# A change to a kernel

A Trainium2 kernel in raw Bass. Each change is traced through the code before it is run; then its result is given, and at the end why.

## The inputs

From the reference program:

~~~python
kernel_name = 'mk_decoder_postln_d2_seqx_r8_8a0f2f'
~~~

The reference program's inputs, by name, type and shape:

~~~text
x: float32 [16, 64, 256]
ctx_2048: float32 [16, 64, 256]
mask_BxS2_ik0: int32 [16, 64]
L0_attn_Wq: float32 [256, 256]
L0_attn_Wk: float32 [64, 256]
L0_attn_Wv: float32 [64, 256]
L0_attn_memory: float32 [64, 64]
L0_attn_memory_norm: float32 [64, 1]
L0_attn_memory_weight: float32 [1]
L0_xattn_Wq: float32 [64, 64]
L0_xattn_bq: float32 [64]
L0_xattn_Wk: float32 [64, 64]
L0_xattn_bk: float32 [64]
L0_xattn_Wv: float32 [64, 64]
L0_xattn_bv: float32 [64]
L0_xattn_Wo: float32 [64, 64]
L0_xattn_bo: float32 [64]
L0_ffn_rw1: float32 [256, 128]
L0_ffn_rw2: float32 [128, 8]
L0_ffn_w1: float32 [8, 256, 1024]
L0_ffn_b1: float32 [8, 1024]
L0_ffn_w2: float32 [8, 1024, 256]
L0_ffn_b2: float32 [8, 256]
L1_attn_Wq: float32 [256, 256]
L1_attn_Wk: float32 [256, 256]
L1_attn_Wv: float32 [256, 256]
L1_attn_Wo: float32 [256, 256]
L1_attn_Wb: float32 [256, 16]
L1_xattn_Wq: float32 [256, 256]
L1_xattn_bq: float32 [256]
L1_xattn_Wk: float32 [256, 256]
L1_xattn_bk: float32 [256]
L1_xattn_Wv: float32 [256, 256]
L1_xattn_bv: float32 [256]
L1_xattn_Wo: float32 [256, 256]
L1_xattn_bo: float32 [256]
L1_xattn_ln_gamma: float32 [256]
L1_xattn_ln_beta: float32 [256]
L1_xattn_residual_scale: float32 []
L1_ffn_gate_weight: float32 [64, 256]
L1_ffn_inv_mapping: int32 [8, 8]
L1_ffn_mask_up_W: float32 [8, 256, 8]
L1_ffn_gate_W: float32 [8, 176, 256]
L1_ffn_gate_qa: float32 [8, 8, 8, 256]
L1_ffn_gate_qb: float32 [8, 8, 176, 8]
L1_ffn_gate_scale: float32 [8, 176]
L1_ffn_up_W: float32 [8, 176, 256]
L1_ffn_up_qa: float32 [8, 8, 8, 256]
L1_ffn_up_qb: float32 [8, 8, 176, 8]
L1_ffn_up_scale: float32 [8, 176]
L1_ffn_down_W: float32 [8, 256, 176]
L1_ffn_down_qa: float32 [8, 8, 8, 176]
L1_ffn_down_qb: float32 [8, 8, 256, 8]
L1_ffn_down_scale: float32 [8, 256]
L1_ffn_sh_gate_W: float32 [352, 256]
L1_ffn_sh_up_W: float32 [352, 256]
L1_ffn_sh_down_W: float32 [256, 352]
~~~

## The kernel

This version passes the check below. Parts that the changes do not touch are left out, as marked.

~~~python
from contextlib import ExitStack
import numpy as np
import concourse.bass as bass
from concourse import mybir
F32 = mybir.dt.float32
F16 = mybir.dt.float16
BF16 = mybir.dt.bfloat16
I32 = mybir.dt.int32
ALU = mybir.AluOpType
ACT = mybir.ActivationFunctionType
AX = mybir.AxisListType
P = 128
B, S, D = 16, 64, 256
NT = B * S // P
KC = D // P
# ... lines 16 to 25 left out
CH, CHUNKS = 16, 4
# ... lines 27 to 31 left out
PACKS = {
    "consts": [("ident", P, (P,)), ("ones", P, (P,)), ("headmask0", P, (H0 // 2,)), ("headmask1", P, (8,)),
# ... lines 34 to 37 left out
               ("before", P, (P,)), ("full_tiles", P, (NT,)), ("tile_no", P, (ROW_TILES,))],
# ... lines 39 to 58 left out
    for name, rows, shape in parts:
# ... lines 60 to 67 left out
    def __init__(self, sem, base=0, before=None):
        self.sem, self.n, self.base, self.before = sem, base, base, before
    def by(self, instruction):
        instruction.then_inc(self.sem, 1)
        self.n += 1
        return self.n
# ... lines 74 to 93 left out
def wide(ap, axis, n):
    v = ap.unsqueeze(axis)
    shape = list(v.shape)
    shape[axis] = n
    return v.to_broadcast(shape)
def build(nc, a):
    ctx = ExitStack()
    with ctx:
# ... lines 102 to 104 left out
        def again(name, old, total):
            renamed.append((name, Signal(old.sem, total, old)))
            return renamed[-1][1]
        ARENA, BEYOND = 48000, 5200
        arena = Arena(ctx.enter_context(nc.sbuf_tensor("arena", [P, ARENA + BEYOND], F32)), ARENA)
        psum = ctx.enter_context(nc.psum_tensor("psum", [P, 8 * BANK], F32))
        def bank(i, n=1):
            return psum[:, i * BANK:(i + n) * BANK]
# ... lines 113 to 190 left out
        bx_ps, ptx_ready, pvx_done, onx_ready, otx_ps, otx_sb, ontx_ps, ontx_sb, yx_ps, yx_read = (
            signal(n) for n in ("bx_ps", "ptx_ready", "pvx_done", "onx_ready", "otx_ps", "otx_sb", "ontx_ps", "ontx_sb",
                                "yx_ps", "yx_read"))
# ... lines 194 to 200 left out
        both = arena.take(E0, NT + 2)
# ... lines 202 to 205 left out
        earlier = arena.take(E0, NT + 2)
# ... lines 207 to 252 left out
        r1_ps, r1_sb, lg_ps, p_exp, p_sub = (
            signal(n) for n in ("r1_ps", "r1_sb", "lg_ps", "p_exp", "p_sub"))
        marks_ready, cnt_ps, wc_ready, wct_ps, wct_sb = (
            signal(n) for n in ("marks_ready", "cnt_ps", "wc_ready", "wct_ps", "wct_sb"))
        b1_gelu, ce_ps, b1_spread, ceb_sb, const_read = (
            signal(n) for n in ("b1_gelu", "ce_ps", "b1_spread", "ceb_sb", "const_read"))
# ... lines 259 to 283 left out
        ti1, nd1 = arena.take(2, CH, CHUNKS * CH), arena.take(CH, CHUNKS * CH)
# ... lines 285 to 288 left out
        kbt1 = [arena.take(B, CHUNKS, 32), ctok.rearrange("p j d -> p (j d)").rearrange("p (b c i) -> p b c i", c=CHUNKS, i=32)]
# ... lines 290 to 305 left out
        na1 = arena.take(CHUNKS, B * KC, P)
        sq1 = kw1 = na1[:, CHUNKS - 1, B * KC - 4:, :].rearrange("p u x -> p (u x)").rearrange("p (a d) -> p a d", a=2)
        end1_at = arena.at
        arena.at = na1_at
        tst1, rm1 = arena.take(B * KC, CHUNKS * CH), arena.take(4, BANK)
# ... lines 311 to 322 left out
        flat_xt = xt.rearrange("p k n -> p (k n)")
        turns1 = [[kp1[:, e, k, 0:2 * D] for k in range(KC)] for e in range(2)]
# ... lines 325 to 331 stand in the diff
         ot1_sb, y1_ps, y1_read, blank1) = (signal(n) for n in (
             "pj1_ps", "pj1_sb", "ss_part", "ss_ready", "ss_std", "bz_exp", "turned1", "tr1_ps", "ft_sb",
# ... lines 334 to 344 left out
        na_dve = again("na_dve", otx_ps, B)
        nd1_ps = again("nd1_ps", r1_ps, 2)
        nd1_sb = again("nd1_sb", r1_sb, 2)
# ... lines 348 to 353 stand in the diff
        unit_pool = again("unit_pool", p_sub, 1)
        rest_ps = again("rest_ps", wct_ps, 1)
        rm1_ready = again("rm1_ready", wct_sb, 4)
        solve_ps = again("solve_ps", cnt_ps, 2)
        xv_act = again("xv_act", ce_ps, 1)
        raw_sb = again("raw_sb", ceb_sb, 1)
# ... lines 360 to 372 left out
        GROUPS, W_ORDER = 4, [*range(NT, 2 * NT), *range(NT)]
        UNITS = B * KC // GROUPS
        SOLVES = CHUNKS * GROUPS
        def invert1(engine, do, step, g):
            inv = ti1[:, g, :, :].rearrange("p j (c i) -> p j c i", c=CHUNKS)
# ... lines 378 to 388 stand in the diff
                                        op=ALU.add), ti1_ready[g] if j == CH - 2 else step)
        GROUP_ORDER = (2, 3, 0, 1)
        def group_units(t, q):
            return xv1.rearrange("p (s m q) x -> p s m q x", s=GROUPS, q=4)[:, GROUP_ORDER[t % GROUPS], :, q, :]
# ... lines 393 to 518 left out
        def _(sp):
# ... lines 520 to 535 left out
            sp.dma_start(a["rows"].rearrange("(j p) d -> p j d", p=P), x).then_inc(rows_out.sem, 16)
# ... lines 537 to 570 left out
            units = xv1.rearrange("p (j i k) x -> p j i (k x)", j=NT, i=2)
            for i in range(2):
                for n in range(CHUNKS):
                    at = S * i + CH * n
                    sp.dma_start(units[32 * n:32 * n + CH, :, i, :], vz1[at:at + CH, :, 0:D]).then_inc(xv1_in.sem, 16)
            for part, (first, end) in enumerate(((0, CH), (CH, KC * B - 4))):
                sp.wait_ge(na_act.sem, na_act.base + end // 2)
                sp.wait_ge(na_dve.sem, na_dve.base + end // 2)
                for chunk in range(1, CHUNKS):
                    rows = slice(32 * chunk, 32 * chunk + CH)
                    sp.dma_start(na1[rows, 0, first:end, :], na1[rows, chunk, first:end, :]).then_inc(gather_dma.sem, 16)
                sp.wait_ge(gather_dma.sem, gather_dma.base + 48 * (part + 1))
            for g in (1, 0):
                mine = a["inverse"][g * P:(g + 1) * P]
                sp.wait_ge(ti1_ready[g].sem, 1)
# ... lines 586 to 592 stand in the diff
            sp.dma_start(w_x1, a["w_xattn1"]).then_inc(loaded["w_xattn1"].sem, 16)
            sp.wait_ge(solve_ps.sem, solve_ps.base + SOLVES)
            sp.dma_start(k5.rearrange("p k n -> p (k n)"), a["kept"][0]).then_inc(k5_in.sem, 16)
# ... lines 596 to 636 left out
        def _(pool):
            def do(instruction, s=pool_step):
                pool.wait_ge(s.sem, s.by(instruction))
# ... lines 640 to 672 left out
            do(last, b1_spread)
# ... lines 674 to 705 left out
            pool.tensor_copy(ident1, c["ident"])
# ... lines 707 to 715 left out
            for m in range(CH):
                pool.memset(ti1.rearrange("p g j (c i) -> p g j c i", c=CHUNKS)[:, :, m, :, m], 1.0)
            do(pool.tensor_copy(spread1[0:32, :].rearrange("p (h i) -> p h i", i=CH), wide(c["ident"][0:32, 0:CH], 1, 8)))
            do(pool.tensor_copy(in_order1.rearrange("p (c i) -> p c i", i=CH),
# ... lines 720 to 738 stand in the diff
                do(pool.tensor_tensor(out=sm, in0=raw1(W_ORDER[n]).rearrange("p (h t) -> p h t", t=S),
                                      in1=wide(mx1[:, n % 2, :], 2, S), op=ALU.subtract), sm_pool)
            pool.wait_ge(rest_ps.sem, rest_ps.base + 2 * 3 * GROUPS)
# ... lines 742 to 745 left out
            pool.wait_ge(solve_ps.sem, solve_ps.base + SOLVES)
# ... lines 747 to 754 left out
            for i in range(4):
# ... lines 756 to 759 left out
                for r in range(2):
                    rows = slice(64 * r, 64 * r + 64)
# ... lines 762 to 772 left out
            for n in range(STEPS):
# ... lines 774 to 776 left out
                cols = slice(half * BANK, (half + 1) * BANK)
                for i, (kind, rows) in enumerate((("g", slice(0, P)), ("silu", slice(64, 64 + TAIL)))):
# ... lines 779 to 782 left out
        def _(pe):
            ident = c["ident"]
            def keep_clock(count, spare, eye=ident):
                for _ in range(count):
                    pe.matmul(bank(spare), eye, wide(eye, 1, BANK // P), start=True, stop=True)
            def turn_x(use, tiles=range(NT)):
                for j in tiles:
# ... lines 790 to 793 left out
                    for k in range(KC):
                        last = pe.transpose(bank(t % 2)[:, k * P:(k + 1) * P], x[:, j, k * P:(k + 1) * P], ident)
# ... lines 796 to 834 left out
            def replicate(u):
# ... lines 836 to 839 left out
                for g in range(2):
                    for i, w in enumerate((c["rep"], c["rep_turned"])):
                        for p in range(2):
                            rows = slice(64 * p, 64 * p + 64)
                            last = pe.matmul(replicated(u, p)[:, g * D:(g + 1) * D], w[rows, g, :], qr[rows, u % 2, i, :],
                                             start=(i == 0), stop=(i == 1), tile_position=(64 * p, 0), skip_group_check=True)
# ... lines 846 to 859 left out
            def scores0(b):
# ... lines 861 to 863 left out
                for pair in range(2):
                    for r in range(2):
                        for e in range(2):
                            rows = slice(64 * e + 32 * r, 64 * e + 32 * r + 32)
                            last = pe.matmul(bank(2 * (b % 2) + r)[64 * e:64 * e + 64, pair * D:(pair + 1) * D],
                                             q0[rows, pair, b * S:(b + 1) * S],
                                             kb0[rows, b, :, :].rearrange("p h t -> p (h t)"), start=True, stop=True,
                                             tile_position=(64 * e + 32 * r, 64 * e), skip_group_check=True)
                s0_ps.by(last)
            def memory0(j):
                if j >= 4 and j % 2 == 0:
                    pe.wait_ge(mem_read.sem, j - 2)
                for pair in range(2):
                    for e in range(2):
                        rows = slice(64 * e, 64 * e + 64)
                        at = (j % 2) * 130 + pair * 65
                        last = pe.matmul(bank(2 + 4 * (j // 2 % 2) + e)[:, at:at + 65], sig0[rows, pair, j * P:(j + 1) * P],
                                         a0["mem"][rows, :], start=True, stop=True, tile_position=(64 * e, 0),
                                         skip_group_check=True)
                mem_ps.by(last)
            def turn_scores0(b):
# ... lines 885 to 887 left out
                for r in range(2):
                    for pair in range(2):
                        for n in range(2):
                            at = (2 * r + pair) * D + n * P
                            to = (2 * r + n) * D + pair * P
                            last = pe.transpose(bank(4, 2)[:, to:to + P], sm0[:, b % 2, at:at + P], ident)
                t0_ps.by(last)
            def values0(b):
# ... lines 896 to 900 left out
                for q in range(4):
                    last = pe.matmul(bank(6)[32 * q:32 * q + 32, (b % 2) * D:(b % 2 + 1) * D], vb0[:, b, q, :],
                                     pt0[:, b % 2, q, :], start=True, stop=True, tile_position=(0, 32 * q),
                                     skip_group_check=True)
                o0_ps.by(last)
            def turn_out0(j):
# ... lines 907 to 909 left out
                for g in range(NQ):
                    last = pe.transpose(bank(7)[:, g * P:(g + 1) * P], ov0[:, j % 2, g, :], ident)
# ... lines 912 to 954 left out
            keep_clock(4, 3)
            def head_rows(h):
                return 32 * (h % 4), 32 * (h % 4) + 32, h // 4
            def first_scores_x(u, tc):
                b, h = divmod(u, HX)
# ... lines 960 to 974 left out
            def keys_by_queries(b, h, n, sc):
                r0, r1, g = head_rows(h)
                pe.matmul(bank(2 + 2 * (n % 2) + h % 2)[:, sc * D:(sc + 1) * D],
                          stack["k"][r0:r1, b, g, sc * P:(sc + 1) * P], stack["q"][r0:r1, b, g, :],
                          start=(sc == 0), stop=False, tile_position=(r0, 0), skip_group_check=True)
            def less_max(b, h, n):
                r0, _, _ = head_rows(h)
                return pe.matmul(bank(2 + 2 * (n % 2) + h % 2), selm[r0:r0 + 32, h, :],
                                 wide(nmtx[r0:r0 + 32, b % 2, :], 1, 2), start=False, stop=True,
                                 tile_position=(r0, 0), skip_group_check=True)
            def pair_x(n):
                b, p = divmod(n, PAIRS)
# ... lines 987 to 1015 left out
            def turn_out_x(b):
# ... lines 1017 to 1019 left out
                for tc in range(2):
                    last = pe.transpose(bank(7)[:, tc * P:(tc + 1) * P], otx[:, b % 2, tc * P:(tc + 1) * P], ident)
                otx_ps.by(last)
            def turn_back_x(b):
                pe.wait_ge(onx_ready.sem, b + 1)
                for tc in range(2):
                    last = pe.transpose(bank(7)[0:S, D + tc * P:D + (tc + 1) * P], onx[:, b % 2, tc, :], ident)
# ... lines 1027 to 1030 left out
            for u in range(NT, 2 * NT + 1):
                if u < 2 * NT:
                    project(u)
                if u == NT + 1:
                    keep_clock(1, 3)
                if u > NT:
                    replicate(u - 1)
            keep_clock(3, 3)
            pe.wait_ge(st_ready.sem, 4 * NT)
            pe.wait_ge(selm_ready.sem, 2)
            for u in range(2 * LEAD):
                for tc in range(2):
                    first_scores_x(u, tc)
                keep_clock(1, 5, ident16)
                if u == HX:
                    turn_max(0)
            for b in range(B + 1):
                for p in range(PAIRS):
# ... lines 1049 to 1056 left out
                    if b == B and p >= 1:
                        keep_clock(2, 5, ident16)
# ... lines 1059 to 1086 left out
            def turn_rows(r):
# ... lines 1088 to 1092 left out
                for k in range(KC):
                    last = pe.transpose(bank(6 + r % 2)[:, k * P:(k + 1) * P], xs[:, r % 2, k * P:(k + 1) * P], ident)
                xst_ps.by(last)
            def const_rows(half):
                pe.wait_ge(ceb_sb.sem, 1)
                pe.wait_ge(xst_sb.sem, xst_sb.base + 2 * half + 4)
                for q in range(4):
                    rows, b, at = slice(32 * q, 32 * q + 2 * E0), (2, 3, 6, 7)[q], (0, 0, D, D)[q]
# ... lines 1101 to 1103 left out
            def up(r):
                pe.wait_ge(w1_in[r % 2].sem, w1_in[r % 2].base + 32 * (r // 2 + 1))
                pe.wait_ge(xst_sb.sem, xst_sb.base + r + 1)
                for n in range(2):
                    if r >= 1:
                        pe.wait_ge(hid_ready.sem, hid_ready.base + 2 * (r - 1) + n + 1)
                    for i in range(4):
                        features = slice((4 * n + i) * P, (4 * n + i + 1) * P)
# ... lines 1112 to 1141 left out
            pe.wait_ge(b1_spread.sem, 1)
# ... lines 1143 to 1164 left out
            keep_clock(2, 7)
            pe.wait_ge(wc_ready.sem, 1)
            for i in range(2):
                for q in range(4):
                    last = pe.matmul(bank(0)[32 * q:32 * q + 2 * E0, i * P:(i + 1) * P], weight_c[:, 4 * i + q, :], ident,
# ... lines 1170 to 1235 left out
            def turn_heads1(j):
# ... lines 1237 to 1239 left out
                for half, parts in enumerate(((qk1[:, j, 0:D], kw1[:, j % 2, :]), (qk1[:, j, D:2 * D],))):
                    if j >= 1:
                        pe.wait_ge(ft_sb.sem, 2 * (j - 1) + half + 1)
                    for n, src in enumerate(parts):
                        for k in range(KC):
                            last = pe.transpose(bank(6 + half)[:, (2 * n + k) * P:(2 * n + k + 1) * P],
                                                src[:, k * P:(k + 1) * P], ident)
                    tr1_ps.by(last)
            def free_key_bank(n):
                if n < 6:
                    return
                m, r = divmod(n - 6, 4)
                if r < 2:
                    pe.wait_ge(na_act.sem, na_act.base + 2 * m + r + 1)
                else:
                    pe.wait_ge(na_dve.sem, na_dve.base + 2 * m + r - 1)
            def keys_by_keys(m):
# ... lines 1257 to 1259 left out
                for u in range(4):
                    b, k = 2 * m + u // 2, u % 2
                    at = slice(b * S, (b + 1) * S)
# ... lines 1263 to 1269 stand in the diff
                        if u == 3:
                            g1_ps.by(last)
# ... lines 1272 to 1280 stand in the diff
                if j < NT:
                    turn_heads1(j)
                if j >= 1:
# ... lines 1284 to 1301 stand in the diff
                    pe.matmul(bank(4 + 2 * (n % 2) + g), ident1, wide(causal1, 1, 8), start=True, stop=False,
                              skip_group_check=True)
                for i in range(2):
                    at = slice((2 * j + i) * S, (2 * j + i + 1) * S)
                    for k in range(KC):
                        for r in range(2):
                            to = ((i * KC + k) * 2 + r) * S
                            for quad in range(4):
                                g, e = divmod(quad, 2)
                                rows = slice(32 * quad, 32 * quad + 32)
                                last = pe.matmul(bank(4 + 2 * (n % 2) + g)[64 * e:64 * e + 64, to:to + S], qt1[rows, k, at],
                                                 kwp1[r][rows, k, at], start=False, stop=True,
                                                 tile_position=(32 * quad, 64 * e), skip_group_check=True)
                a1_ps.by(last)
            def turn_probs1(n):
# ... lines 1317 to 1319 left out
                for i in range(4):
                    last = pe.transpose(bank(6 + n % 2)[:, i * P:(i + 1) * P], sm1[:, n % 2, i * P:(i + 1) * P],
                                        ident)
                pt_ps.by(last)
# ... lines 1324 to 1334 stand in the diff
                    n = 2 * t + m
                    if n >= 4:
                        pe.wait_ge(rm1_ready.sem, rm1_ready.base + n - 3)
                    for q in range(4):
                        u = UNITS * group + 4 * m + q
                        lhs = na1[rows, chunk, u, :] if chunk else spread1
                        last = pe.matmul(bank(n % 4)[:, q * P:(q + 1) * P], lhs, xv1[rows, u, :], start=True, stop=True)
                    rest_ps.by(last)
            def solved_chunk(t):
                chunk, group = divmod(t, GROUPS)
                group = GROUP_ORDER[group]
# ... lines 1346 to 1352 stand in the diff
                        u = UNITS * group + 4 * m + q
                        last = pe.matmul(bank(4 + t % 2)[32 * q:32 * q + CH, m * P:(m + 1) * P],
                                         tst1[:, u, chunk * CH:(chunk + 1) * CH],
                                         rm1[:, (2 * t + m) % 4, q * P:(q + 1) * P], start=True, stop=True,
                                         tile_position=(0, 32 * q))
                solve_ps.by(last)
            pe.wait_ge(causal_ready.sem, causal_ready.base + 1)
            for n in range(NT):
# ... lines 1361 to 1377 stand in the diff
                    pe.wait_ge(vb1_sb.sem, b // 4 - 1)
                for r in range(2):
                    last = pe.matmul(bank(6 + b // 4 % 2)[64 * r:64 * r + 64, (b % 4) * P:(b % 4 + 1) * P],
                                     in_order1,
# ... lines 1382 to 1397 left out
            def turn_out1(j):
# ... lines 1399 to 1401 left out
                for k in range(KC):
                    last = pe.transpose(bank(2 + j % 2)[:, k * P:(k + 1) * P], on1[:, j % 2, k * P:(k + 1) * P],
                                        ident)
# ... lines 1405 to 1413 left out
            def scores5(j):
# ... lines 1415 to 1417 left out
                for i in range(2):
                    b = 2 * j + i
                    for k in range(KC):
                        for r in range(2):
                            for quad in range(4):
                                g, e = divmod(quad, 2)
                                rows, at = slice(32 * quad, 32 * quad + 32), ((i * KC + k) * 2 + r) * S
                                last = pe.matmul(bank(2 + 2 * (j % 2) + g)[64 * e:64 * e + 64, at:at + S],
                                                 kb5[rows, b, k, r, :], q5[rows, k, b * S:(b + 1) * S], start=True, stop=True,
                                                 tile_position=(32 * quad, 64 * e), skip_group_check=True)
# ... lines 1428 to 1438 left out
            def turn_out5(j):
# ... lines 1440 to 1442 left out
                for k in range(KC):
                    last = pe.transpose(bank(0)[:, k * P:(k + 1) * P], on5[:, j % 2, k * P:(k + 1) * P], ident)
# ... lines 1445 to 1479 left out
            for j in range(NT + 2):
# ... lines 1481 to 1486 left out
                if j == NT + 1:
                    keep_clock(3, 5)
# ... lines 1489 to 1500 left out
            def fuse_in(n):
# ... lines 1502 to 1505 left out
                cols = slice(half * BANK, (half + 1) * BANK)
                for k in range(KC):
                    bank_free(pe, (("x", k), n))
                for k in range(KC):
                    rows = slice(64 * k, 64 * k + 64)
# ... lines 1511 to 1541 left out
            def outputs(n):
# ... lines 1543 to 1546 left out
                for i in range(2):
                    for u in range(2):
                        cols = slice(u * D, (u + 1) * D)
# ... lines 1550 to 1553 left out
                for t in range(4):
                    pe.matmul(tile_sum(4 * half + t), h6[:, half, t * P:(t + 1) * P], e["dw"], start=False, stop=False,
                              skip_group_check=True)
                pe.wait_ge(mid_dve.sem, mid_dve.base + by_dve[key] + 1)
                for t in range(4):
                    out6_ps.by(pe.matmul(tile_sum(4 * half + t), ha6[:, half, t * P:(t + 1) * P], e["dwx"], start=False,
                                         stop=(n >= STEPS - 2), skip_group_check=True))
            pe.wait_ge(loaded["w_ffn1"].sem, 16)
            keep_clock(6, 5)
# ... lines 1563 to 1570 left out
            def shared_down(n, tiles):
                pe.wait_ge(sh_h.sem, sh_h.base + len(SHARED) * (n + 1))
                for t in tiles:
                    for c4, rows in enumerate(SHARED):
                        last = pe.matmul(tile_sum(4 * n + t), hs6[0:rows, c4, t * P:(t + 1) * P],
                                         f1["shd"][0:rows, c4, :], start=(t % 2 == 0 and c4 == 0), stop=False,
                                         skip_group_check=True)
# ... lines 1578 to 1581 left out
            for j in range(NT):
                last = pe.transpose(bank(6 + j // 4)[0:E1, (j % 4) * P:(j % 4 + 1) * P], prob6[:, j, :], ident)
# ... lines 1584 to 1595 left out
            for j in range(NT):
                last = pe.transpose(bank(6 + j // 4)[0:FX * KX + FX, (j % 4) * P:(j % 4 + 1) * P], mt6[:, j, :], ident)
# ... lines 1598 to 1616 left out
        def _(act):
            def do(instruction, s=act_step):
                act.wait_ge(s.sem, s.by(instruction))
            def copy_xt(use, tiles=range(NT)):
                for j in tiles:
                    t = (use - 1) * NT + j
                    act.wait_ge(xt_ps.sem, t + 1)
                    xt_sb.by(act.activation(xt[:, :, j * P:(j + 1) * P],
                                            bank(t % 2)[:, 0:D].rearrange("p (k n) -> p k n", k=KC), ACT.Copy))
            def ln_sqrt(part, lo=0, hi=NT):
                act.wait_ge(ln_var.sem, norm_no[part] + 1)
# ... lines 1628 to 1632 left out
            def table_of(function):
                do(act.activation(spare[:, 0:1], c["ident"][:, 0:1], function))
            def keep_project0(u):
                n, pair = PROJECT0[u]
                act.wait_ge(q_ps.sem, u + 1)
                at = slice(n * BANK, (n + 1) * BANK)
                q_sb.by(act.activation(kt0[:, at] if pair is None else q0[:, pair, at], bank(2 + u % 2), ACT.Copy))
            def hi_part(u):
                for p in range(2):
# ... lines 1642 to 1644 left out
                    hi_ready.by(act.activation(hi16[:, u % 2, p, :], replicated(u, p), ACT.Copy))
            def keep_v0(i):
# ... lines 1647 to 1651 left out
                for r in range(2):
                    rows = slice(64 * r, 64 * r + 64)
# ... lines 1654 to 1660 left out
            for u in range(NT + 1):
                if u < 4:
                    keep_project0(u + 2)
                if u >= 1:
# ... lines 1665 to 1671 stand in the diff
            vx_sb.by(act.activation(bo_x, bank(0)[:, 0:1], ACT.Identity, bias=x0["bo"]))
            act.wait_ge(pool_step.sem, 7)
            for n in range(NT):
# ... lines 1675 to 1678 left out
                vx_sb.by(act.activation(dst, src.rearrange("p a (x h c) -> p a x h c", h=2, c=DHX), ACT.Copy))
# ... lines 1680 to 1685 left out
            def keep_values0(b):
# ... lines 1687 to 1691 left out
                ov0_sb.by(act.activation(ov0[:, b // 2 % 2, :, (b % 2) * S:(b % 2 + 1) * S],
                                         bank(6)[:, (b % 2) * D:(b % 2 + 1) * D].rearrange("p (g s) -> p g s", g=NQ), ACT.Copy))
# ... lines 1694 to 1703 left out
            def copy_max(b):
# ... lines 1705 to 1707 left out
                nmtx_sb.by(act.activation(nmtx[:, b % 2, :], bank(6).bitcast(BF16)[:, 2 * D:3 * D], ACT.Copy))
            def copy_out(b):
# ... lines 1710 to 1712 left out
                otx_sb.by(act.activation(otx[:, b % 2, :], bank(6)[:, 0:D], ACT.Copy))
            def copy_back(b):
# ... lines 1715 to 1717 left out
                ontx_sb.by(act.activation(ontx[0:S, b % 2, :], bank(7)[0:S, D:2 * D], ACT.Copy))
# ... lines 1719 to 1750 left out
            for q in range(4):
                rows = slice(32 * q, 32 * q + 2 * E0)
                wct_sb.by(act.activation(wct[rows, 0:2 * P], bank(0)[rows, 0:2 * P], ACT.Copy))
# ... lines 1754 to 1769 left out
            def keep_v5(i):
                act.wait_ge(v5_ps.sem, i + 1)
                v5_sb.by(act.activation(v_kept[:, 4 * i:4 * i + 4, :].rearrange("p b x -> p (b x)"), bank(4 + i % 2), ACT.Copy))
# ... lines 1773 to 1785 left out
            for j in range(NT):
# ... lines 1787 to 1792 left out
                pj1_sb.by(act.activation(vz1[:, j, :], bank(3 + 2 * (j % 2))[:, 0:D + H1], ACT.Copy))
# ... lines 1794 to 1799 left out
            def keep_products(m):
                for r in range(2):
# ... lines 1802 to 1808 stand in the diff
                    act.activation(qt1[:, :, j * P:(j + 1) * P], bank(6)[:, 0:D].rearrange("p (k t) -> p k t", k=KC),
                                   ACT.Copy)
                    if j == 0:
                        act.wait_ge(pads_blank.sem, pads_blank.base + 2)
                    for k in range(KC):
                        last = act.activation(
                            kbt1[k][:, 2 * j:2 * j + 2, :, 0:CH].rearrange("p b c i -> p (b c) i"),
                            bank(6)[:, D + k * P:D + (k + 1) * P].rearrange("p (a i) -> p a i", i=CH), ACT.Copy)
# ... lines 1817 to 1823 left out
                if j >= 1:
                    keep_products(j - 1)
# ... lines 1826 to 1836 stand in the diff
                        last = act.activation(
                            kwp1[e][:, k, j * P:(j + 1) * P].rearrange("p (a i) -> p a i", i=CH),
# ... lines 1839 to 1841 left out
            act.wait_ge(xv1_in.sem, xv1_in.base + 16 * 2 * CHUNKS)
            for n in range(2 * NT):
                act.wait_ge(a1_ps.sem, n // 2 + 1)
                raw_sb.by(act.activation(raw1(W_ORDER[n]), bank(4 + 2 * (n // 2 % 2) + n % 2), ACT.Copy))
            def exp1(n):
                if n < POOL_FROM:
                    act.wait_ge(sm_ready.sem, n + 1)
                else:
                    act.wait_ge(sm_pool.sem, sm_pool.base + n - POOL_FROM + 1)
                sm_exp.by(act.activation(sm1[:, n % 2, :], sm1[:, n % 2, :], ACT.Exp, scale=float(DH1) ** -0.5))
            def keep_probs(n):
# ... lines 1853 to 1855 left out
                        act.wait_ge(ti1_out[g].sem, 16)
                pt_sb.by(act.activation(pt1[:, W_ORDER[n], :], bank(6 + n % 2), ACT.Copy))
# ... lines 1858 to 1864 stand in the diff
            for n in range(2):
                exp1(n)
            for t in range(SOLVES + 1):
                if t >= 1:
                    keep_solved(t - 1)
                if t < SOLVES:
# ... lines 1871 to 1874 left out
            for j in range(NT):
# ... lines 1876 to 1878 left out
                ot1_sb.by(act.activation(ot1[:, j % 2, :, :], bank(2 + j % 2)[:, 0:D]
                                         .rearrange("p (k t) -> p k t", k=KC), ACT.Copy))
# ... lines 1881 to 1894 left out
            def copy_out5(j):
# ... lines 1896 to 1898 left out
                ot5_sb.by(act.activation(ot5[:, j % 2, :, :], bank(0)[:, 0:D]
                                         .rearrange("p (k t) -> p k t", k=KC), ACT.Copy))
# ... lines 1901 to 1933 left out
            for i in range(2):
                act.wait_ge(wd6_ps.sem, wd6_ps.base + i + 1)
                wd6_sb.by(act.activation(wd6[0:E1, i * BANK:(i + 1) * BANK], bank(6 + i)[0:E1, :], ACT.Copy))
# ... lines 1937 to 1939 left out
            for i in range(2):
                act.wait_ge(wt6_ps.sem, wt6_ps.base + i + 1)
                wt6_sb.by(act.activation(wt6[0:FX * KX + FX, i * BANK:(i + 1) * BANK], bank(6 + i)[0:FX * KX + FX, :],
                                         ACT.Copy))
            shared_silu(1, parts6[1:])
            for n in range(STEPS):
                for i, (kind, src, dst) in enumerate((("g", slice(0, P), slice(0, P)),
                                                      ("t", slice(0, TAIL), slice(64, 64 + TAIL)))):
# ... lines 1948 to 1963 left out
        def _(dve):
            def do(instruction, s=dve_step):
                dve.wait_ge(s.sem, s.by(instruction))
# ... lines 1967 to 1979 left out
            def over_std(part, lo, hi):
                dve.wait_ge(ln_std.sem, norm_no[part] + 1)
# ... lines 1982 to 1989 left out
            def normalise(part, use):
                add_eps(0, NT)
                over_std(part, 0, NT)
# ... lines 1993 to 2048 left out
            dve.wait_ge(loaded["consts"].sem, 16)
            for u in range(NT + 1):
                if u < NT:
# ... lines 2052 to 2058 stand in the diff
            for m in range(2):
                memory_out0(m)
            softmax0(0)
# ... lines 2062 to 2077 left out
            def row_max(u):
                b, h = divmod(u, HX)
# ... lines 2080 to 2099 left out
            def add_x(b):
                j, half = b // 2, slice(64 * (b % 2), 64 * (b % 2) + 64)
# ... lines 2102 to 2108 left out
            do(dve.tensor_copy(ident16, c["ident"]), selm_ready)
# ... lines 2110 to 2179 left out
            for half in range(2):
                mine = slice(half * NT, (half + 1) * NT)
# ... lines 2182 to 2221 left out
            def add_const(half):
                dve.wait_ge(const_ps.sem, const_ps.base + half + 1)
                for i, at in enumerate((0, D)):
                    tiles = slice(4 * half + 2 * i, 4 * half + 2 * i + 2)
# ... lines 2226 to 2286 left out
            dve.wait_ge(v5_out.sem, 16)
            def keep_last_products(m):
# ... lines 2289 to 2295 stand in the diff
                    dve.wait_ge(tr1_ps.sem, 2 * (j - 1))
                key = qk1[:, j, D:2 * D].rearrange("p (h c) -> p h c", c=DH1)
# ... lines 2298 to 2304 left out
            dve.wait_ge(na_act.sem, na_act.base + 2 * NT)
            for chunk in (1, 3):
# ... lines 2307 to 2313 stand in the diff
                if n >= 2:
                    dve.wait_ge(pt_ps.sem, n - 1)
                sm = sm1[:, n % 2, :].rearrange("p (h t) -> p h t", t=S)
                scores = raw1(W_ORDER[n]).rearrange("p (h t) -> p h t", t=S)
                if n >= POOL_FROM:
                    if n >= POOL_FROM + 2:
                        dve.wait_ge(sm_pool.sem, sm_pool.base + n - POOL_FROM - 1)
# ... lines 2321 to 2325 left out
            def own_heads(t):
                for m in range(2):
                    n = 2 * t + m
                    dve.wait_ge(rest_ps.sem, rest_ps.base + n + 1)
                    if n >= 4:
                        dve.wait_ge(solve_ps.sem, solve_ps.base + n // 2 - 1)
                    do(dve.tensor_tensor(out=rm1[:, n % 4, :].rearrange("p (u h v) -> p u h v", u=4, h=8),
                                         in0=bank(n % 4).rearrange("p (u h v) -> p u h v", u=4, h=8),
# ... lines 2334 to 2343 stand in the diff
                src = bank(6 + i % 2).rearrange("p (q c) -> p q c", c=DH1)
                dst = vb1[:, 4 * i:4 * i + 4, :, :].rearrange("p b q (r c) -> p (b q) r c", r=2)
                dve.tensor_copy(dst[0:64, :, 0, 0:DH1], src[0:64, :, :])
# ... lines 2347 to 2384 left out
            for first in (32, 64):
                for at in range(first, 96, 32):
                    rows = slice(at, at + 32)
# ... lines 2388 to 2445 left out
            def shared_hidden(m):
                n, c4 = divmod(m, len(SHARED))
# ... lines 2448 to 2520 left out
            def hidden6(n, i):
                kind, src, rows = (("u", slice(0, P), P), ("t", slice(64, 64 + TAIL), TAIL))[i]
# ... lines 2523 to 2535 left out
            def down_ranks6(n):
                half = n % 2
                dve.wait_ge(mid_ps.sem, mid_ps.base + ring[("d", 0), n] + 1)
                for u in range(2):
                    cols, rows = slice(u * D, (u + 1) * D), slice(64 * u, 64 * u + 64)
# ... lines 2541 to 2575 left out
def constants():
# ... lines 2577 to 2579 left out
    k["ident"] = np.eye(P, dtype=n)
# ... lines 2581 to 2594 left out
    term = r % 32 // 8
    k["lo_q"] = -(term >= 2).astype(n)[:, None]
    k["lo_k"] = -(term % 2 == 1).astype(n)[:, None]
# ... lines 2598 to 2613 left out
def packed(parts, arrays):
    out = []
    for name, rows, shape in parts:
        part = np.asarray(arrays[name], dtype=np.float32).reshape(rows, -1)
        out.append(np.concatenate([part, np.zeros((P - rows, part.shape[1]), np.float32)]))
    return np.ascontiguousarray(np.concatenate(out, 1))
def chunks(w, rows=P):
# ... lines 2621 to 2706 left out
    for name, rows in (("rows", B * S), ("returned", 2 * B * S + ROW_TILES * P)):
# ... lines 2708 to 2713 left out
~~~

## The check

Each version is built for the chip and then run in the instruction-level simulator with its race detector on. The run must end, and the outputs must be finite and agree with the reference within bounds. A version can fail by a data race, a semaphore race, a deadlock, NaN or inf, wrong values, a read of memory that it has not written, or a refusal by the build. The simulator fills memory that was never written with NaN and refuses most reads of bytes that still belong to an earlier tile.

## Change 1, to the kernel above

~~~diff
--- before.py
+++ after.py
@@ -325,7 +325,7 @@
         sm1 = flat_xt[:, 0:4 * D].rearrange("p (a d) -> p a d", a=2)
         term1 = flat_xt[:, 4 * D:5 * D]
         in_order1 = flat_xt[:, 6 * D:6 * D + S]
-        POOL_FROM = 6
+        POOL_FROM = 2
         spread1 = std1.rearrange("p j h -> p (j h)")
         (pj1_ps, pj1_sb, ss_part, ss_ready, ss_std, bz_exp, turned1, tr1_ps, ft_sb, kb1_ready, a1_ps,
          sm_ready, sm_exp, pt_ps, pt_sb, vb1_ps, vb1_sb, o1_ps, on1_ready, ot1_ps,
@@ -348,6 +348,7 @@
         gather_dma = again("gather_dma", yx_ps, B)
         gather_last = again("gather_last", yx_read, B)
         parity_act = again("parity_act", p_exp, 1)
+        xv_dve = again("xv_dve", b1_spread, 1)
         mx_ready = again("mx_ready", lanes_ready, 2)
         sm_pool = again("sm_pool", marks_ready, 2)
         ti1_blank = again("ti1_blank", lg_ps, 1)
@@ -378,11 +379,15 @@
             if g == 0:
                 less = nd1.rearrange("p j (c i) -> p j c i", c=CHUNKS)
             else:
-                less = bank(0, 2).rearrange("p (i c j) -> p j c i", i=CH, c=CHUNKS)
-            terms = (term1, bank(2))[g]
+                less = bank(0, 4).rearrange("p (i w) -> p i w", i=CH)[:, :, 0:S]
+                less = less.rearrange("p i (c j) -> p j c i", c=CHUNKS)
+            spares = bank(0).rearrange("p (c w) -> p c w", c=CHUNKS)[:, :, S:2 * S]
             for j in range(CH - 1):
                 n = CH - 1 - j
-                term = terms[:, 0:(j + 1) * CHUNKS * n].rearrange("p (m c i) -> p m c i", c=CHUNKS, i=n)
+                if g == 0:
+                    term = term1[:, 0:(j + 1) * CHUNKS * n].rearrange("p (m c i) -> p m c i", c=CHUNKS, i=n)
+                else:
+                    term = spares[:, :, 0:(j + 1) * n].rearrange("p c (m i) -> p m c i", i=n)
                 do(engine.tensor_tensor(out=term, in0=wide(less[:, j, :, j + 1:CH], 1, j + 1),
                                         in1=wide(inv[:, 0:j + 1, :, j], 3, n), op=ALU.mult))
                 do(engine.tensor_tensor(out=inv[:, 0:j + 1, :, j + 1:CH], in0=inv[:, 0:j + 1, :, j + 1:CH], in1=term,
@@ -586,7 +591,7 @@
                 sp.dma_start(mine, ti1[:, g, :, :].rearrange("p j x -> p (j x)")).then_inc(ti1_out[g].sem, 16)
                 sp.wait_ge(ti1_out[g].sem, 16)
                 if g == 1:
-                    sp.wait_ge(nd1_ps.sem, nd1_ps.base + 4)
+                    sp.wait_ge(nd1_ps.sem, nd1_ps.base + 8)
                 sp.dma_start(tst1[:, g * CH:(g + 1) * CH, :], mine.rearrange("(u h) (j x) -> (h j) u x", h=8, j=CH))\
                   .then_inc(tst1_in[g].sem, 16)
             sp.wait_ge(a1_ps.sem, NT)
@@ -720,19 +725,21 @@
                                 c["ident"].rearrange("p (c w) -> p c w", c=CHUNKS)[:, :, 0:CH]), ti1_blank)
             for j in range(2, 4):
                 keys_by_parity(j)
-            pool.wait_ge(nd1_sb.sem, nd1_sb.base + 2)
+            pool.wait_ge(nd1_sb.sem, nd1_sb.base + 4)
             invert1(pool, do, pool_step, 0)
-            pool.wait_ge(nd1_ps.sem, nd1_ps.base + 4)
+            pool.wait_ge(nd1_ps.sem, nd1_ps.base + 8)
             for group in GROUP_ORDER:
                 units = slice(UNITS * group, UNITS * group + UNITS)
                 do(pool.tensor_copy(na1[32:64, 1, units, :].rearrange("p u (h i) -> p (u h) i", i=CH),
                                     wide(c["ident"][32:64, 32:32 + CH], 1, UNITS * 8)), unit_pool)
                 do(pool.memset(na1[64:96, 1, units, :], 0.0), unit_pool)
-            for chunk in (2, 3):
-                rows = slice(32 * chunk, 32 * chunk + 32)
-                do(pool.tensor_copy(na1[rows, chunk, :, :].rearrange("p u (h i) -> p (u h) i", i=CH),
-                                    wide(c["ident"][rows, 32 * chunk:32 * chunk + CH], 1, B * KC * 8)), unit_pool)
             for n in range(POOL_FROM, 2 * NT):
+                if n < POOL_FROM + 2 * GROUPS:
+                    chunk, group = divmod(n - POOL_FROM + 2 * GROUPS, GROUPS)
+                    rows = slice(32 * chunk, 32 * chunk + 32)
+                    units = slice(UNITS * GROUP_ORDER[group], UNITS * GROUP_ORDER[group] + UNITS)
+                    do(pool.tensor_copy(na1[rows, chunk, units, :].rearrange("p u (h i) -> p (u h) i", i=CH),
+                                        wide(c["ident"][rows, 32 * chunk:32 * chunk + CH], 1, UNITS * 8)), unit_pool)
                 pool.wait_ge(mx_ready.sem, mx_ready.base + n - POOL_FROM + 1)
                 pool.wait_ge(pt_ps.sem, n - 1)
                 sm = sm1[:, n % 2, :].rearrange("p (h t) -> p h t", t=S)
@@ -1263,7 +1270,7 @@
                     for r in range(4):
                         rows = slice(32 * r, 32 * r + 32)
                         last = pe.matmul(
-                            bank((4 * m + r) % 6).rearrange("p (c u e i) -> p c u e i", c=CHUNKS, u=4, e=2)[:, :, u, :, :],
+                            bank((4 * m + r + 2) % 6).rearrange("p (c u e i) -> p c u e i", c=CHUNKS, u=4, e=2)[:, :, u, :, :],
                             kbt1[k][rows, b, :, :].rearrange("p c i -> p (c i)"),
                             kp1[rows, :, k, at].rearrange("p e (c i) -> p c e i", i=CH),
                             start=True, stop=True, tile_position=(32 * r, 0), skip_group_check=True)
@@ -1272,9 +1279,9 @@
             def turn_diagonal(g, banks):
                 rows = na1[:, 0, :, :].rearrange("p u (h i) -> p (u h) i", i=CH)
                 for i in range(CH):
-                    last = pe.matmul(bank(banks[i // 8])[:, i % 8 * S:(i % 8 + 1) * S], rows[:, g * P:(g + 1) * P, i],
-                                     in_order1, start=True, stop=True, skip_group_check=True)
-                    if i % 8 == 7:
+                    last = pe.matmul(bank(banks[i // 4])[:, i % 4 * P:(i % 4 + 1) * P], rows[:, g * P:(g + 1) * P, i],
+                                     wide(in_order1, 1, 2), start=True, stop=True, skip_group_check=True)
+                    if i % 4 == 3:
                         nd1_ps.by(last)
             keep_clock(8, 0)
             for j in range(NT + 1):
@@ -1284,18 +1291,19 @@
                     keys_by_keys(j - 1)
             pe.wait_ge(gather_dma.sem, gather_dma.base + 48)
             pe.wait_ge(ti1_blank.sem, ti1_blank.base + 1)
-            turn_diagonal(0, (6, 7))
+            pe.wait_ge(na_dve.sem, na_dve.base + 2 * (NT - 1))
+            turn_diagonal(0, range(4, 8))
             pe.wait_ge(gather_dma.sem, gather_dma.base + 96)
             pe.wait_ge(gather_last.sem, gather_last.base + 3)
-            turn_diagonal(1, range(2))
+            turn_diagonal(1, range(4))
             def scores1(n):
                 j = W_ORDER[2 * n] // 2
                 if j < 4:
                     pe.wait_ge(kb1_ready.sem, j + 1)
                 else:
                     pe.wait_ge(parity_act.sem, parity_act.base + j - 3)
-                if n == 1:
-                    pe.wait_ge(nd1_sb.sem, nd1_sb.base + 2)
+                if n < 2:
+                    pe.wait_ge(nd1_sb.sem, nd1_sb.base + 2 * n + 2)
                 if n >= 2:
                     pe.wait_ge(raw_sb.sem, raw_sb.base + 2 * (n - 2) + 2)
                 for g in range(2):
@@ -1324,11 +1332,12 @@
             def rest_of_chunk(t):
                 chunk, group = divmod(t, GROUPS)
                 if chunk:
-                    pe.wait_ge(xv_act.sem, xv_act.base + 4 * (t - GROUPS) + 4)
+                    pe.wait_ge(xv_act.sem, xv_act.base + 3 * (t - GROUPS) + 3)
+                    pe.wait_ge(xv_dve.sem, xv_dve.base + t - GROUPS + 1)
                     if chunk == 1:
                         pe.wait_ge(unit_pool.sem, unit_pool.base + 2 * group + 2)
                     else:
-                        pe.wait_ge(unit_pool.sem, unit_pool.base + 2 * GROUPS + chunk - 1)
+                        pe.wait_ge(unit_pool.sem, unit_pool.base + GROUPS * chunk + group + 1)
                 rows = slice(0, (P, 96, 96, P)[chunk])
                 group = GROUP_ORDER[group]
                 for m in range(2):
@@ -1346,7 +1355,8 @@
                 if t in (0, GROUPS // 2):
                     pe.wait_ge(tst1_in[group // 2].sem, 16)
                 if t >= 2:
-                    pe.wait_ge(xv_act.sem, xv_act.base + 4 * (t - 2) + 4)
+                    pe.wait_ge(xv_act.sem, xv_act.base + 3 * (t - 2) + 3)
+                    pe.wait_ge(xv_dve.sem, xv_dve.base + t - 1)
                 for m in range(2):
                     pe.wait_ge(rm1_ready.sem, rm1_ready.base + 2 * t + m + 1)
                     for q in range(4):
@@ -1361,17 +1371,20 @@
                 scores1(n)
             pe.wait_ge(ti1_ready[1].sem, 1)
             pe.wait_ge(xv1_in.sem, xv1_in.base + 16 * 2 * CHUNKS)
-            pe.wait_ge(raw_sb.sem, raw_sb.base + 2 * NT)
             for t in range(SOLVES + 1):
                 if t < SOLVES:
                     rest_of_chunk(t)
+                if t == 0:
+                    pe.wait_ge(raw_sb.sem, raw_sb.base + 2 * NT)
                 if t == 1:
                     keep_clock(2, 5)
                 if t >= 1:
                     solved_chunk(t - 1)
                 if t < SOLVES:
                     turn_probs1(t)
-            pe.wait_ge(xv_act.sem, xv_act.base + 4 * SOLVES)
+            keep_clock(2, 2)
+            pe.wait_ge(xv_act.sem, xv_act.base + 3 * SOLVES)
+            pe.wait_ge(xv_dve.sem, xv_dve.base + SOLVES)
             pe.wait_ge(pt_sb.sem, 2 * NT)
             for b in range(B):
                 if b >= 8 and b % 4 == 0:
@@ -1665,7 +1678,7 @@
                     hi_part(u - 1)
                 if 5 <= u < 7:
                     keep_v0(u - 5)
-                if u == 7:
+                if u == 5:
                     act.wait_ge(q_sb.sem, 6)
                     elu_exp.by(act.activation(sig0, q0, ACT.Exp))
             act.wait_ge(vx_ps.sem, 1)
@@ -1802,7 +1815,7 @@
                     act.wait_ge(g1_ps.sem, g1_ps.base + 4 * m + r + 1)
                     na_act.by(act.activation(
                         na1[:, :, 4 * m:4 * m + 4, 32 * r:32 * r + 32],
-                        bank((4 * m + r) % 6).rearrange("p (c u x) -> p c u x", c=CHUNKS, u=4), ACT.Copy))
+                        bank((4 * m + r + 2) % 6).rearrange("p (c u x) -> p c u x", c=CHUNKS, u=4), ACT.Copy))
             for j in range(NT + 1):
                 if j < NT:
                     act.wait_ge(tr1_ps.sem, 2 * j + 1)
@@ -1826,11 +1839,12 @@
             act.wait_ge(na_act.sem, na_act.base + 2 * NT)
             act.wait_ge(na_dve.sem, na_dve.base + 2 * NT)
             gather_last.by(act.activation(na1[64:96, 0, B * KC - 4:, :], na1[64:96, 2, B * KC - 4:, :], ACT.Copy))
-            for half in range(2):
-                act.wait_ge(nd1_ps.sem, nd1_ps.base + half + 1)
+            for part in range(4):
+                act.wait_ge(nd1_ps.sem, nd1_ps.base + part + 1)
                 nd1_sb.by(act.activation(
-                    nd1.rearrange("p j (c i) -> p i c j", c=CHUNKS)[:, 8 * half:8 * half + 8, :, :],
-                    bank(6 + half).rearrange("p (i c j) -> p i c j", i=8, c=CHUNKS), ACT.Copy))
+                    nd1.rearrange("p j (c i) -> p i c j", c=CHUNKS)[:, 4 * part:4 * part + 4, :, :],
+                    bank(4 + part).rearrange("p (i w) -> p i w", i=4)[:, :, 0:S].rearrange("p i (c j) -> p i c j", c=CHUNKS),
+                    ACT.Copy))
             for j in range(4, NT):
                 for k in range(KC):
                     for e in range(2):
@@ -1858,7 +1872,7 @@
             def keep_solved(t):
                 chunk = t // GROUPS
                 act.wait_ge(solve_ps.sem, solve_ps.base + t + 1)
-                for q in range(4):
+                for q in range(3):
                     xv_act.by(act.activation(group_units(t, q)[32 * chunk:32 * chunk + CH],
                                              bank(4 + t % 2)[32 * q:32 * q + CH, 0:D].rearrange("p (m x) -> p m x", m=2),
                                              ACT.Copy))
@@ -2052,7 +2066,7 @@
                     rope_x(u)
                 if u >= 1:
                     stack_x(u - 1)
-                if u == 7:
+                if u == 6:
                     dve.wait_ge(elu_exp.sem, 1)
                     do(dve.tensor_scalar(sig0, sig0, 1.0, -1.0, ALU.min, ALU.add))
                     do(dve.tensor_tensor(out=sig0, in0=q0, in1=sig0, op=ALU.max), elu_ready)
@@ -2289,7 +2303,7 @@
                 for r in (2, 3):
                     dve.wait_ge(g1_ps.sem, g1_ps.base + 4 * m + r + 1)
                     na_dve.by(dve.tensor_copy(na1[:, :, 4 * m:4 * m + 4, 32 * r:32 * r + 32],
-                                              bank((4 * m + r) % 6).rearrange("p (c u x) -> p c u x", c=CHUNKS, u=4)))
+                                              bank((4 * m + r + 2) % 6).rearrange("p (c u x) -> p c u x", c=CHUNKS, u=4)))
                 dve.wait_ge(na_dve.sem, na_dve.n)
             for j in range(NT):
                 if j >= 2:
@@ -2307,7 +2321,7 @@
                 rows = slice(32 * chunk, 32 * chunk + 32)
                 do(dve.tensor_copy(na1[rows, 0, B * KC - 4:, :], na1[rows, chunk, B * KC - 4:, :]), gather_last)
             dve.wait_ge(ti1_blank.sem, ti1_blank.base + 1)
-            dve.wait_ge(nd1_ps.sem, nd1_ps.base + 4)
+            dve.wait_ge(nd1_ps.sem, nd1_ps.base + 8)
             invert1(dve, do, dve_step, 1)
             def softmax1(n):
                 dve.wait_ge(raw_sb.sem, raw_sb.base + n + 1)
@@ -2334,10 +2348,17 @@
                                          in1=wide(wide(c["headmask1"], 2, DH1), 1, 4), op=ALU.mult), rm1_ready)
             for n in range(2):
                 softmax1(n)
+            def keep_last_solved(t):
+                dve.wait_ge(solve_ps.sem, solve_ps.base + t + 1)
+                xv_dve.by(dve.tensor_copy(group_units(t, 3)[32 * (t // GROUPS):32 * (t // GROUPS) + CH],
+                                          bank(4 + t % 2)[96:96 + CH, 0:D].rearrange("p (m x) -> p m x", m=2)))
             for t in range(SOLVES):
                 own_heads(t)
+                if t >= 1:
+                    keep_last_solved(t - 1)
                 if t + 2 < 2 * NT:
                     softmax1(t + 2)
+            keep_last_solved(SOLVES - 1)
             for i in range(4):
                 dve.wait_ge(vb1_ps.sem, i + 1)
                 dve.wait_ge(blank1.sem, 3)
~~~

### Trace

1. Hunks, in order.
 - `POOL_FROM` 6→2: softmax split, `mx1`, `sm1`, `sm_pool`.
 - `xv_dve`, a new name on the `b1_spread` semaphore, base 1.
 - `invert1`: `less` for g=1 spans banks 0-3, scratch `spares` in bank 0.
 - SP: `nd1_ps` +4→+8.
 - Pool: `nd1_sb` +4, `nd1_ps` +8, identity rows of `na1` chunks 2 and 3 per group inside the softmax loop.
 - Key banks rotate by 2 (PE, ACT, DVE).
 - `turn_diagonal`: four banks, 128 columns per i.
 - `scores1` waits on `nd1_sb`; `rest_of_chunk` and `solved_chunk` wait on `xv_act` ×3 plus `xv_dve`; the `raw_sb` wait moves; `keep_clock(2, 2)` is new.
 - ACT: elu exp at u=5, four `nd1` copies, `keep_solved` with q<3.
 - DVE: elu at u=6, `nd1_ps` +8, `keep_last_solved`.

2. The new semaphore name. `do(last, b1_spread)` gives one increment, from Pool; PE executes `pe.wait_ge(b1_spread.sem, 1)` long before its solves. The first `xv_dve` increment follows a DVE wait on `solve_ps`, raised by that same PE later. Base 1 is right, and the old wait cannot be met by the new increments.

3. `turn_diagonal` and its counts. i=0..15, output `bank(banks[i // 4])[:, i % 4 * P:...]`: four blocks of 128 fp32 fill 512 columns, one bank. The moving operand `wide(in_order1, 1, 2)` is [P,2,64], which is 128 columns. `i % 4 == 3` gives 4 increments per call, 8 in all. SP, Pool and DVE wait +8; ACT waits `part + 1`, 1..4. ACT makes 4 `nd1_sb` increments, Pool waits +4. All agree. ACT's source [:, :, 0:64] split (c j) is [P,4,4,16], as is the destination slice `4 * part:4 * part + 4`.

4. Does the scratch overlap the matrix that is being read? `less` reads w 0..63 of each 128-wide block; `spares` is w 64..127 of the four blocks in bank 0. Scratch per chunk is (j+1)(15-j): 15 at j=0, 64 at j=7, 15 at j=14. The maximum is exactly 64 and fits. Those columns were written by the duplicate half of the matmul and are rewritten by DVE before each read. The layout (m i) in each c, seen as m c i, matches the shape [P, j+1, 4, n] of the other operands. In the product, `less` is PSUM and `inv` is SBUF; in the sum only `term` is PSUM. The Trainium skill allows one PSUM tensor input per VectorE instruction, so both are legal. The output is fp32.

5. Key banks. With n=4m+r the bank is (n+2)%6. n=0..3 gives 2,3,4,5; n=12..15 gives 2,3,4,5; n=28..31 gives 0,1,2,3. ACT and DVE use the same expression. `free_key_bank(n)` waits for the reader of n-6, which is still the same bank. Does m=0 now hit banks 4 and 5 while projection tile 7 is being read? ACT's read of `bank(3 + 2 * (j % 2))` precedes its head-turn copies in program order, and key products need those copies. The reader of the other projection bank and the waits at the head of `keys_by_keys` are in left-out lines; nothing printed shows an opening.

6. Diagonal 0 on banks 4..7. Banks 4 and 5 were last filled by n=26,27, m=6, r=2,3, both read by DVE as `na_dve` counts 13 and 14. The new wait is `2 * (NT - 1)` = 14: exact. Banks 6 and 7 were already its targets, under the same waits. Diagonal 1 on banks 0..3: n=28..31 are read by ACT (15, 16) and DVE (15, 16). `gather_last` +3 includes ACT's copy, issued after waits for na_act 16 and na_dve 16. Closed.

7. `scores1`: n=0 writes banks 4,5 and waits `nd1_sb` +2 (parts 0,1 read); n=1 writes 6,7 and waits +4. Meanwhile DVE works on banks 0..3. `rest_of_chunk(0)` writes banks 0,1 only after `ti1_ready[1]`, set by DVE's last inversion step. The moved `raw_sb` wait protects banks 4..7, first touched by `turn_probs1(0)` (bank 6), which follows it. `spread1` is written by Pool before `ti1_blank`, waited for earlier.

8. `unit_pool`. Chunk 1 gives 2 per group, 8. In the loop n=2 gives divmod(8,4)=(2,0), n=5 (2,3), n=6 (3,0), n=9 (3,3). Increments 9..16. PE waits `GROUPS * chunk + group + 1`: t=8 →9, t=11 →12, t=12 →13, t=15 →16, with `group` taken before the GROUP_ORDER mapping, as Pool's index is. Pool's earlier `nd1_ps` +8 implies every gather read of chunks 1..3 is done.

9. Splitting the solved copies. ACT makes 3 increments per t, DVE 1. `rest_of_chunk(t)`: t=4 waits 3 and 1; t=15 waits 36 and 12. `solved_chunk(2)` waits 3 and 1; `solved_chunk(15)` waits 42 and 14, freeing bank 5 from t=13. After the loop it is 48 and 16. Do ACT and DVE collide in bank 4+t%2? ACT reads partitions 0..79 in three quadrants, DVE reads 96..111. The Trainium skill's PSUM page says different quadrants of one bank may be accessed at once. Destinations are disjoint q units of `xv1`. PE's read of those rows in `rest_of_chunk(t)` ends before `solve_ps` t+1, since matmuls complete in order.

10. Is there a cycle with DVE in the solve path and Pool from n=2? DVE trip t: `own_heads(t)` needs rest t; `keep_last_solved(t-1)` needs `solved_chunk(t-1)`, which needs `rm1_ready` 2t from DVE trip t-1 and `xv_dve` t-2 from DVE trip t-2. `softmax1(t+2)` needs `pt_ps` t+1 (PE trip t) and, from n=4, `sm_pool` t-1, which is Pool n=t. Pool n=t needs `mx_ready` from DVE trip t-2 and `pt_ps` t-1 from PE trip t-2. `turn_probs1(t)` needs exp(t), behind Pool n=t. At t=0: rest 0, turn 0 (exp 0 came from DVE directly), own_heads 0, softmax 2, Pool 2, exp 2. At t=8: chunk 2 needs Pool n=2. At t=12: Pool n=6, whose copy precedes its `mx_ready` wait. At t=15: `keep_last_solved(15)` follows the loop. Every edge goes backwards; no cycle.

11. Reuse of the softmax slots. `mx1[:, n % 2]` is rewritten at n=4 after `sm_pool` 1, Pool's n=2. `sm1` slots 0 and 1 pass from DVE (n=0,1) to Pool (n=2,3), which waits `pt_ps` n-1 = 1 and 2, the turns of n-2. Raw scores are ordered for Pool through DVE's `raw_sb` wait before `mx_ready`.

12. `keep_clock(2, 2)` writes bank 2, last filled at n=30 and read by `own_heads(15)`. `solved_chunk(15)` waited `rm1_ready` +32, after that read. Closed.

13. The earlier elu. ACT has called `keep_project0(5)` by u=3, so q_sb 6 is reached before u=5. DVE's wait at u=6 needs ACT through hi_part(4), which depends on earlier DVE ropes, and through keep_v0(0). Whether `sig0` shares bytes with something live at u=5, and whether a left-out wait counts `dve_step` or a later name assumes the old `xv_act` total, cannot be seen.

14. Weighing. No printed count, bank or alias is left open. The riskiest new access is DVE's read of partitions 96..111 beside ACT in one bank, closed by the quadrant rule and by PE's `pe.wait_ge(xv_dve.sem, xv_dve.base + t - 1)`. What remains is the unseen ownership of `sig0` and of the projection banks. The forecast is a pass.

Verdict before the run: it passes the check (chance of passing: 82 in 100).

### Result

The version passed the check. It also gave the right result on a Trainium2 chip.

## Why change 1 passed

A near version failed with a data race:

~~~text
PsumBankConflict: PSUM bank conflict (core 0): PE WRITE(psum) and the earlier DVE READ(psum) both use PSUM bank 4, partitions 0-31, and nothing orders them: the earlier instruction is DVE instruction #582 and engine PE is only synchronized with DVE instructions through #581.
Prior Instruction I-11629 : DVE TensorCopy wait:S[ontx_ps]>=43 out=[dt.float32@arena_set+31982:[[53200, 128], [4096, 4], [128, 4], [1, 32]]] in=[dt.float32@psum_set+2048:[[4096, 128], [1, 512]]]  update:S[otx_ps]++1
[cut]
~~~

From that version to this one:

~~~diff
--- before.py
+++ after.py
@@ -1292,4 +1292,5 @@
             pe.wait_ge(gather_dma.sem, gather_dma.base + 48)
             pe.wait_ge(ti1_blank.sem, ti1_blank.base + 1)
+            pe.wait_ge(na_dve.sem, na_dve.base + 2 * (NT - 1))
             turn_diagonal(0, range(4, 8))
             pe.wait_ge(gather_dma.sem, gather_dma.base + 96)
~~~

The easiest place to break is `turn_diagonal(0, range(4, 8))`. The old call used banks 6 and 7, and key products use only banks 0 to 5, so no key read could meet it. Now banks 4 and 5 hold key products n=26 and 27, since `(4 * m + r + 2) % 6` gives 4 and 5 at m=6, r=2,3. DVE copies them out and raises `na_dve` to 13 and 14.

The printed waits before that call stop short. `free_key_bank(28)` and `(29)` ask for `na_dve` 11 and 12, n=30 and 31 ask only for `na_act`, and the first gather part depends on 8. The added `pe.wait_ge(na_dve.sem, na_dve.base + 2 * (NT - 1))` asks for 14, covering both reads.

The near version lacks only that line. Its message names a DVE TensorCopy from `psum_set+2048`, which is bank 4 (4 × 512). It waits for 43, which is 27 for m=6, r=2 on a base of 16. The PE write it meets is likely the first diagonal matmul, as that instruction is not printed. The rule comes from the message and the PSUM page: two engines on one bank and quadrant must be ordered.

The split of the solved copies rests on the page's other half, that different quadrants of a bank do not collide.

The trace in hindsight. The forecast was right. Step 6 decided it: it placed n=26 and 27 in banks 4 and 5, read at `na_dve` counts 13 and 14, and matched them to the wait for 14, the very reads that the near version exposes. The counts of steps 3, 4, 8, 9, 10 and 12 come out the same again. Steps 5 and 13 rested partly on left-out lines: the projection banks, the bytes of `sig0` and the names after `xv_act`. The simulator pass settles that the checker finds no conflict or shared count there; for the chip, one right result was reported.

To carry over. When a PE write moves to PSUM banks that another phase used, find the last reader of each new bank and check that PE's waits cover that reader's count, directly or through a later signal such as `gather_last` here. Waits inherited from a rotating-bank scheme may stop at an earlier tile.
